# A change to a kernel

A Trainium2 kernel in raw Bass. Each change is traced through the code before it is run; then its result is given, and at the end why.

## The inputs

The reference program's inputs, by name, type and shape:

~~~text
x: float32 [8, 256, 160]
ctx_2048: float32 [8, 512, 256]
fside_S_0: float32 [256]
L0_xattn_Wq: float32 [160, 160]
L0_xattn_Wk: float32 [256, 160]
L0_xattn_Wv: float32 [256, 160]
L0_xattn_Wk_ip: float32 [256, 160]
L0_xattn_Wv_ip: float32 [256, 160]
L0_xattn_Wout: float32 [160, 160]
L0_xattn_bout: float32 [160]
L1_xattn_Wq: float32 [160, 160]
L1_xattn_Wk: float32 [160, 256]
L1_xattn_Wv: float32 [160, 256]
L1_xattn_Wk_ip: float32 [160, 256]
L1_xattn_Wv_ip: float32 [160, 256]
L1_xattn_Wo: float32 [160, 160]
L1_xattn_bo: float32 [160]
~~~

## The kernel

This version passes the check below. Parts that the changes do not touch are left out, as marked.

~~~python
from contextlib import ExitStack
import concourse.bass as bass
from concourse import mybir
F32 = mybir.dt.float32
BF16 = mybir.dt.bfloat16
ACT = mybir.ActivationFunctionType
ALU = mybir.AluOpType
AX = mybir.AxisListType.X
B, S, C, CD, L, T = 8, 256, 160, 256, 512, 77
H = 20
D = C // H
SCALE = float(D) ** -0.5
SEM_SCALE = 0.5
P = 128
LAYERS = 2
ITEMS = LAYERS * B
HG = 4
NG = H // HG
QT = S // P
KC = L // P
PARTS = 3
STACK = PARTS * PARTS * D
MROW = 96
MR = 2 * PARTS
KROWS = MROW + MR
RING = 10
FUSED = 4
VW = 32
IPC = 9
class Signal:
    def __init__(self, sem, per, unit=1):
        self.sem, self.per, self.unit = sem, per, unit
    def start(self, eng):
        eng.sem_inc(self.sem, self.per * self.unit)
# ... lines 35 to 45 stand in the diff
        def sb(name, shape, dt=F32):
            return ctx.enter_context(nc.sbuf_tensor(name, shape, dt))
        def sem(name):
            return ctx.enter_context(nc.semaphore(name))
        wkt = sb("wkt", [P, 2, 3 * P])
        wki = sb("wki", [P, 2, 3 * P])
        wvt = sb("wvt", [P, 2, LAYERS * C])
        wvi = sb("wvi", [P, 2, LAYERS * C])
        wq_sb = sb("wq_sb", [P, LAYERS, 2, 2 * P])
        wo_sb = sb("wo_sb", [P, LAYERS, NG, C])
# ... lines 56 to 64 stand in the diff
        qt32 = sb("qt32", [P, 2, S])
        gram = sb("gram", [T, L])
        e_txt = sb("e_txt", [P, QT, T])
# ... lines 68 to 70 left out
        ks = sb("ks", [P, NG, HG, L], BF16)
        qs = sb("qs", [P, NG, HG, S], BF16)
        vals = sb("vals", [P, LAYERS, B, KC + 1, C])
        vtile = sb("vtile", [P, NG, KC, HG, VW])
        probs = sb("probs", [P, RING, KC * S])
        sem_q = sb("sem_q", [P, QT, L - T])
        sem_k = sb("sem_k", [P, PARTS, KC * S], BF16)
        fused = sb("fused", [P, FUSED, L - T], BF16)
        mx = sb("mx", [P, NG, QT, 2, HG])
        mres = sb("mres", [P, QT, 2, HG])
# ... lines 81 to 87 stand in the diff
        q_parts = sb("q_parts", [P, PARTS, 2 * S], BF16)
        q_rest = sb("q_rest", [P, 2 * S])
        UNITS = ["k0", "krem", "q", "k1", "s0", "s1"]
# ... lines 91 to 95 left out
        bank = [ctx.enter_context(nc.psum_tensor(f"bank{i}", [P, 512], F32)) for i in range(2)]
        sc = [ctx.enter_context(nc.psum_tensor(f"by_key{i}", [P, 2, 512], F32)) for i in range(2)]
        pv_bank = ctx.enter_context(nc.psum_tensor("pv_bank", [P, 512], F32))
# ... lines 99 to 105 stand in the diff
        waited_pool = sem("waited_pool")
        waited_dve = sem("waited_dve")
# ... lines 108 to 119 stand in the diff
        m_split = Signal(sem("m_split"), 4 * NG)
        m_turned = Signal(sem("m_turned"), NG)
        m_row_out = Signal(sem("m_row_out"), NG)
        m_row_in = Signal(sem("m_row_in"), HG * NG, 16)
        s_ready = Signal(sem("s_ready"), H)
        probs_ready = Signal(sem("probs_ready"), H)
        v_placed = Signal(sem("v_placed"), NG)
        pv_ready = Signal(sem("pv_ready"), NG)
# ... lines 128 to 137 stand in the diff
        y_stored = Signal(sem("y_stored"), 2, 16)
        q1_mm = Signal(sem("q1_mm"), 1)
        q1_hi = Signal(sem("q1_hi"), 1)
# ... lines 141 to 159 stand in the diff
        block = ctx.enter_context(nc.Block())
        def passes(item):
            def run(eng):
                for layer in range(LAYERS):
# ... lines 164 to 166 left out
                        item(n, layer)
                    item(n0 + B - 1, layer)
# ... lines 169 to 209 stand in the diff
                        if load_next:
                            sp.wait_ge(products.sem, products.at(b, pe_job["v4"]))
# ... lines 212 to 214 left out
                    sp.wait_ge(split_done.sem, split_done.at(b, 2 * u + 2))
                    done = unit_stored[u].sem
                    src = parts[u]
# ... lines 218 to 223 stand in the diff
                            dst = k_stack[int(name[1]), b, r, :, 0:P, :]
                            sp.dma_start(dst.rearrange("i c k -> c i k"), src).then_inc(done, 16)
                        elif name == "krem":
                            for layer in range(LAYERS):
                                dst = k_stack[layer, b, r, :, P:C, :]
                                sp.dma_start(dst.rearrange("i c k -> c i k"),
                                             src[layer * CT:(layer + 1) * CT]).then_inc(done, 16)
                        else:
                            dst = q_stack[0, b, :, r, 0:P, :]
# ... lines 233 to 243 stand in the diff
                sp.dma_start(ks[0:STACK, g, :, :], k_stack[layer, b].rearrange(
                    "j i (d h) k -> (j i d) h k", d=D)[:, HG * g:HG * g + HG, :]).then_inc(kq_in[g].sem, 16)
# ... lines 246 to 258 left out
            def item(n, layer):
                b = n - layer * B
                edge = isinstance(n, int)
                last_of_layer = edge and b == B - 1
                nxt = None if edge and n == ITEMS - 1 else ((1, 0) if last_of_layer else (layer, b + 1))
                for g in range(NG):
# ... lines 265 to 270 stand in the diff
                            sp.wait_ge(q1_stored.sem, q1_stored.at(nxt[1], 6))
                        load_kq(*nxt, g - 1)
# ... lines 273 to 298 left out
            def store_y(n, layer):
                sp.wait_ge(y_ready.sem, y_ready.at(n, 2))
                dst = (x1_dram if layer == 0 else out)[n - layer * B]
# ... lines 302 to 305 left out
            sp.wait_ge(y_stored.sem, y_stored.at(ITEMS - 1, 2))
        @block.gpsimd
# ... lines 308 to 317 stand in the diff
                    pool.wait_ge(unit_stored[u].sem, unit_stored[u].at(b, 0))
                    pool.sem_inc(waited_pool, 1)
                    pool.tensor_copy(parts[u][:, 1, :], rest[u]).then_inc(split_done.sem, 1)
# ... lines 321 to 331 left out
            def split_max(n, g):
# ... lines 333 to 344 left out
                pool.wait_ge(m_split.sem, m_split.at(n, at + 2))
                pool.sem_inc(waited_pool, 1)
# ... lines 347 to 362 stand in the diff
            for g in range(NG - 1):
                place_values(0, 0, 0, g)
            split_max(0, 0)
            def item(n, layer):
                b = n - layer * B
                edge = isinstance(n, int)
                last_of_layer = edge and b == B - 1
                nxt = None if edge and n == ITEMS - 1 else ((1, 0) if last_of_layer else (layer, b + 1))
                for g in range(NG):
# ... lines 372 to 379 left out
                    if g >= 2 and nxt is not None:
                        pool.wait_ge(pv_ready.sem, pv_ready.at(n, g - 1))
                        place_values(n + 1, *nxt, g - 2)
                    if g == NG - 1 and nxt is not None:
# ... lines 384 to 392 stand in the diff
                        pool.sem_inc(waited_pool, 1)
                        pool.tensor_copy(q_parts[:, 1, :], q_rest[:, :]).then_inc(q1_split.sem, 1)
                        pool.wait_ge(q1_split.sem, q1_split.at(n - 1, 1))
# ... lines 396 to 407 stand in the diff
                        "v2": ("d", "s1_r", 0), "txt": ("d", "k0_r", 1), "v3": ("d", "krem_r", 1),
                        "v4": ("d", "q_r", 1), "pT": ("d", "k1_r", 1), "semq0": ("a", "gram", 1),
                        "semq1": ("a", "v0", 1), "s0": ("a", "v1", 1), "s1": ("a", "v2", 1)}[name]
                sig, jobs = (act_prep, act_job) if last[0] == "a" else (dve_prep, dve_job)
                pe.wait_ge(sig.sem, sig.at(b, jobs[last[1]] - (0 if last[2] else sig.per)))
            def done(mm):
                mm.then_inc(products.sem, 1)
            with pe.Fori(0, B) as b:
                def keys(name, cols):
                    o = pbank[(pe_job[name] - 1) % 8]
                    free_bank(b, name)
                    for w, ks_ in ((wkt, slice(0, T)), (wki, slice(T, L))):
                        for a in range(2):
                            mm = pe.matmul(o[:, ks_], w[:, a, cols], ctx_sb[:, a, ks_],
                                           start=(a == 0), stop=(a == 1))
                    done(mm)
                def values(i):
                    name = f"v{i}"
                    o = pbank[(pe_job[name] - 1) % 8][:, 0:LAYERS * C]
                    free_bank(b, name)
                    w = wvt if i == 0 else wvi
                    c = max(i - 1, 0)
                    for a in range(2):
                        mm = pe.matmul(o, ctx_sb[:, a, c * P:(c + 1) * P], w[:, a, :],
                                       start=(a == 0), stop=(a == 1))
                    done(mm)
                pe.wait_ge(ctx_in.sem, ctx_in.at(b, 2))
# ... lines 435 to 440 stand in the diff
                    pe.matmul(o[:, m, :], wq_sb[:, 0, 0, m * P:(m + 1) * P], x_sb[:, 0, :], start=True, stop=False)
                    mm = pe.matmul(o[:, m, :], wq_sb[0:CT, 0, 1, m * P:(m + 1) * P], x_sb[0:CT, 1, :],
# ... lines 443 to 467 left out
                pe.wait_ge(act_prep.sem, act_prep.at(b, act_job["pT"]))
# ... lines 469 to 472 left out
                for h in range(2):
                    free_bank(b, f"s{h}")
                    for c in range(2):
                        k = 2 * h + c
                        mm = pe.matmul(pbank[6 + h][:, c * S:(c + 1) * S], gram[:, k * P:(k + 1) * P],
                                       pT_txt[:, :], start=True, stop=True)
                    done(mm)
# ... lines 480 to 541 stand in the diff
                for m in range(2):
                    o = misc[:, m * S:(m + 1) * S]
                    pe.matmul(o, wq_sb[:, 1, 0, m * P:(m + 1) * P], y_sb[:, 0, :], start=True, stop=False)
                    mm = pe.matmul(o, wq_sb[0:CT, 1, 1, m * P:(m + 1) * P], y_sb[0:CT, 1, :],
# ... lines 546 to 577 stand in the diff
                        if g == 2 and q1_here(n, layer):
                            pe.wait_ge(q1_rest.sem, q1_rest.at(n - 1, 1))
# ... lines 580 to 599 stand in the diff
                    mm = pe.matmul(misc[0:c1 - c0, m * S:(m + 1) * S], wo_sb[:, 1, g, c0:c1],
                                   hs[:, g, :], start=(g == 0), stop=(g == NG - 1))
            mm.then_inc(y_mm.sem, 1)
        @block.scalar
# ... lines 604 to 610 stand in the diff
                    return pbank[(pe_job[name] - 1) % 8]
                def copy(name, dst, src, **kw):
                    return act.activation(dst, src, kw.pop("func", ACT.Copy), **kw).then_inc(act_prep.sem, 1)
# ... lines 614 to 616 left out
                def values(i):
                    act.wait_ge(products.sem, products.at(b, pe_job[f"v{i}"]))
                    keep = {"scale": rows_sb[:, i:i + 1]} if i < 2 else {}
                    copy("v", vals[:, :, bass.ds(b, 1), i, :].rearrange("p l a c -> p (l a) c"),
                         bank_of(f"v{i}")[:, 0:LAYERS * C].rearrange("p (l c) -> p l c", l=LAYERS), **keep)
# ... lines 622 to 632 left out
                act.wait_ge(products.sem, products.at(b, pe_job["gram"]))
# ... lines 634 to 640 left out
                for i in range(3, 5):
                    values(i)
                act.wait_ge(products.sem, products.at(b, pe_job["pT"]))
# ... lines 644 to 659 stand in the diff
                act.activation(mrow[:, :], misc[0:MR * HG, :].bitcast(BF16)[:, 0:S], ACT.Copy)\
                    .then_inc(m_row_out.sem, 1)
            def copy_pv(n, g):
                act.wait_ge(pv_ready.sem, pv_ready.at(n, g + 1))
                act.wait_ge(hs_ready.sem, hs_ready.at(n, g))
                act.activation(pv_sb[:, :], pv_bank[:, 0:S], ACT.Copy).then_inc(pv_copied.sem, 1)
            take_m_rows(0, 0)
# ... lines 667 to 674 stand in the diff
                        copy_pv(n - 1, NG - 1)
                    if g < NG - 1:
# ... lines 677 to 684 stand in the diff
                        act.activation(q_parts[:, 0, :], misc[:, :], ACT.Copy).then_inc(q1_hi.sem, 1)
            passes(item)(act)
            copy_pv(ITEMS - 1, NG - 1)
        @block.vector
# ... lines 689 to 695 stand in the diff
                def take_rest(u):
                    name = UNITS[u]
                    dve.wait_ge(act_prep.sem, act_prep.at(b, act_job[name + "_hi"]))
# ... lines 699 to 708 left out
                dve.wait_ge(act_prep.sem, act_prep.at(b, act_job["e1"]))
# ... lines 710 to 715 left out
                for t in range(QT):
                    dve.wait_ge(products.sem, products.at(b, pe_job[f"semq{t}"]))
# ... lines 718 to 743 stand in the diff
                dve.wait_ge(y_stored.sem, y_stored.at(n, 0))
                for m, rows in enumerate((P, CT)):
                    dve.scalar_tensor_tensor(out=y_sb[0:rows, m, :], in0=misc[0:rows, m * S:(m + 1) * S],
# ... lines 747 to 769 stand in the diff
                        dve.wait_ge(q1_hi.sem, q1_hi.at(n - 1, 1))
                        dve.wait_ge(q1_split.sem, q1_split.at(n - 1, 0))
                        dve.tensor_tensor(q_rest[:, :], misc[:, :], q_parts[:, 0, :], ALU.subtract)\
# ... lines 773 to 778 stand in the diff
           L1_xattn_Wv_ip, L1_xattn_Wo, L1_xattn_bo):
    import numpy as np
# ... lines 781 to 798 left out
    kind = np.zeros((MR, L), f)
    kind[:PARTS, :T] = -1
    kind[PARTS:, T:] = -1
    ones = np.zeros((P, KC, VW), f)
# ... lines 803 to 812 stand in the diff
    arrays = {
        "xT": np.asarray(x).transpose(0, 2, 1),
        "ctxT": np.asarray(ctx_2048).transpose(0, 2, 1),
        "mask": np.asarray(fside_S_0),
        "wk_text": side_by_side(L0_xattn_Wk, np.asarray(L1_xattn_Wk).T),
        "wk_ip": side_by_side(L0_xattn_Wk_ip, np.asarray(L1_xattn_Wk_ip).T),
        "wv_text": np.concatenate([np.asarray(L0_xattn_Wv), np.asarray(L1_xattn_Wv).T], axis=1),
        "wv_ip": np.concatenate([np.asarray(L0_xattn_Wv_ip), np.asarray(L1_xattn_Wv_ip).T], axis=1),
        "wq": wq,
        "wo": np.stack([by_value_rows(L0_xattn_Wout), by_value_rows(np.asarray(L1_xattn_Wo).T)]),
        "bo": np.stack([np.asarray(L0_xattn_bout), np.asarray(L1_xattn_bo)]),
# ... lines 824 to 830 stand in the diff
    nc = bacc.Bacc("TRN2", target_bir_lowering=False, num_devices=1)
    args = [nc.dram_tensor(k, v.shape, mybir.dt.from_np(v.dtype), kind="ExternalInput").ap()
# ... lines 833 to 837 left out
~~~

## The check

Each version is built for the chip and then run in the instruction-level simulator with its race detector on. The run must end, and the outputs must be finite and agree with the reference within bounds. A version can fail by a data race, a semaphore race, a deadlock, NaN or inf, wrong values, a read of memory that it has not written, or a refusal by the build. The simulator fills memory that was never written with NaN and refuses most reads of bytes that still belong to an earlier tile.

## Change 1, to the kernel above

~~~diff
--- before.py
+++ after.py
@@ -35,11 +35,12 @@
     def at(self, turn, count):
         return turn * (self.per * self.unit) + (self.per + count) * self.unit
 def build(nc, xT, ctxT, mask, wk_text, wk_ip, wv_text, wv_ip, wq, wo, bo,
-          ident, key_kind, value_ones, den_of, first_rows, out):
+          ident, key_kind, value_ones, den_pick, first_rows, out):
     k_stack = nc.dram_tensor("k_stack", (LAYERS, B, PARTS, PARTS, D * H, L), BF16, kind="Internal").ap()
     q_stack = nc.dram_tensor("q_stack", (LAYERS, B, PARTS, PARTS, D * H, S), BF16, kind="Internal").ap()
     sem_q_dram = nc.dram_tensor("sem_q_dram", (B, P, QT, L - T), F32, kind="Internal").ap()
     sem_k_dram = nc.dram_tensor("sem_k_dram", (B, P, PARTS, KC * S), BF16, kind="Internal").ap()
+    sem_k32_dram = nc.dram_tensor("sem_k32_dram", (B, P, KC * S), F32, kind="Internal").ap()
     x1_dram = nc.dram_tensor("x1_dram", (B, C, S), F32, kind="Internal").ap()
     CT = C - P
     with ExitStack() as ctx:
@@ -56,9 +57,9 @@
         bo_sb = sb("bo_sb", [P, LAYERS, 2])
         id_f = sb("id_f", [P, P])
         id_b = sb("id_b", [P, P], BF16)
-        den_sb = sb("den_sb", [P, P])
+        pick_sb = sb("pick_sb", [P, 2 * HG])
         rows_sb = sb("rows_sb", [P, 2])
-        mask_sb = sb("mask_sb", [P, S])
+        mask_sb = sb("mask_sb", [P, LAYERS, QT])
         ctx_sb = sb("ctx_sb", [P, 2, L])
         x_sb = sb("x_sb", [P, 2, S])
         kt32 = sb("kt32", [P, 2, T])
@@ -81,7 +82,9 @@
         mpart = sb("mpart", [P, QT, 2, PARTS, HG], BF16)
         mrow = sb("mrow", [MR * HG, S], BF16)
         pv_sb = sb("pv_sb", [P, S])
-        inv = sb("inv", [P, S])
+        inv = sb("inv", [P, QT, HG, 2])
+        inv_wide = sb("inv_wide", [P, QT, HG, VW])
+        sem_k32 = sb("sem_k32", [P, KC * S])
         hs = sb("hs", [P, NG, S])
         res = sb("res", [P, 2, S])
         y_sb = sb("y_sb", [P, 2, S])
@@ -99,7 +102,8 @@
         misc = ctx.enter_context(nc.psum_tensor("misc", [P, 512], F32))
         pbank = [sc[0][:, 0, :], sc[0][:, 1, :], sc[1][:, 0, :], sc[1][:, 1, :],
                  bank[0][:, :], bank[1][:, :], pv_bank[:, :], misc[:, :]]
-        consts_in = sem("consts_in")
+        keys_in = sem("keys_in")
+        weights_in = sem("weights_in")
         init_done = sem("init_done")
         kinds_in = sem("kinds_in")
         id_b_ready = sem("id_b_ready")
@@ -108,12 +112,13 @@
         ctx_in = Signal(sem("ctx_in"), 2, 16)
         x_in = Signal(sem("x_in"), 2, 16)
         products = Signal(sem("products"), 16)
-        act_prep = Signal(sem("act_prep"), 18)
+        act_prep = Signal(sem("act_prep"), 20)
         dve_prep = Signal(sem("dve_prep"), 13)
         split_done = Signal(sem("split_done"), 12)
         unit_stored = [Signal(sem(f"stored_{u}"), k, 16) for u, k in zip(UNITS, (3, 6, 6, 3, 1, 1))]
         sem_q_stored = Signal(sem("sem_q_stored"), 1, 16)
-        prep_signals = [ctx_in, x_in, products, act_prep, dve_prep, split_done, sem_q_stored, *unit_stored]
+        sem_k32_stored = Signal(sem("sem_k32_stored"), 1, 16)
+        prep_signals = [ctx_in, x_in, products, act_prep, dve_prep, split_done, sem_q_stored, sem_k32_stored, *unit_stored]
         kq_in = [Signal(sem(f"kq_in{g}"), 2, 16) for g in range(NG)]
         a_ready = Signal(sem("a_ready"), 2 * H)
         a_taken = Signal(sem("a_taken"), 2 * H)
@@ -128,10 +133,12 @@
         pv_copied = Signal(sem("pv_copied"), NG)
         den_ready = Signal(sem("den_ready"), NG)
         inv_ready = Signal(sem("inv_ready"), NG)
-        hs_unmasked = Signal(sem("hs_unmasked"), NG)
+        inv_widened = Signal(sem("inv_widened"), NG)
+        scale_ready = Signal(sem("scale_ready"), NG)
+        s_added = Signal(sem("s_added"), 2 * NG)
         hs_ready = Signal(sem("hs_ready"), NG)
         sem_q_in = Signal(sem("sem_q_in"), 1, 16)
-        sem_k_in = Signal(sem("sem_k_in"), 1, 16)
+        sem_k_in = Signal(sem("sem_k_in"), 2, 16)
         res_in = Signal(sem("res_in"), 2, 16)
         y_mm = Signal(sem("y_mm"), 1)
         y_ready = Signal(sem("y_ready"), 2)
@@ -141,19 +148,19 @@
         q1_rest = Signal(sem("q1_rest"), 1)
         q1_split = Signal(sem("q1_split"), 2)
         q1_stored = Signal(sem("q1_stored"), 6, 16)
-        pe_signals = [a_ready, m_turned, s_ready, pv_ready, den_ready, y_mm, q1_mm, products]
+        pe_signals = [a_ready, m_turned, s_ready, pv_ready, den_ready, scale_ready, y_mm, q1_mm, products]
         act_signals = [act_prep, m_row_out, probs_ready, pv_copied, q1_hi]
-        dve_signals = [dve_prep, a_taken, inv_ready, y_ready, q1_rest]
-        pool_signals = [split_done, m_split, v_placed, hs_unmasked, hs_ready, q1_split]
-        dma_signals = [ctx_in, x_in, *unit_stored, sem_q_stored, *kq_in, m_row_in, sem_q_in, sem_k_in,
+        dve_signals = [dve_prep, a_taken, s_added, inv_ready, hs_ready, y_ready, q1_rest]
+        pool_signals = [split_done, m_split, v_placed, inv_widened, q1_split]
+        dma_signals = [ctx_in, x_in, *unit_stored, sem_q_stored, sem_k32_stored, *kq_in, m_row_in, sem_q_in, sem_k_in,
                        res_in, y_stored, q1_stored]
-        N_CONST = 7 + 5 * LAYERS + HG
+        N_WEIGHTS = 6 + 5 * LAYERS
         pe_job = {n: i + 1 for i, n in enumerate(
             ["k0", "krem", "q", "k1", "gram", "v0", "v1", "v2",
              "txt", "v3", "v4", "pT", "semq0", "semq1", "s0", "s1"])}
         act_job = {n: i + 1 for i, n in enumerate(
             ["k0_32", "k0_hi", "krem_32", "krem_hi", "q_32", "q_hi", "k1_hi", "gram", "v0", "v1", "v2",
-             "e0", "e1", "v3", "v4", "pT", "s0_hi", "s1_hi"])}
+             "e0", "e1", "v3", "v4", "pT", "s0_32", "s0_hi", "s1_32", "s1_hi"])}
         dve_job = {n: i + 1 for i, n in enumerate(
             ["k0_r", "krem_r", "q_r", "k1_r", "max", "nmax", "rsum", "p0", "p1", "semq0", "semq1",
              "s0_r", "s1_r"])}
@@ -169,41 +176,37 @@
             return run
         def q1_here(n, layer):
             return (layer == 0 and not (isinstance(n, int) and n == 0)) or (isinstance(n, int) and n == B)
+        def made(layer, j):
+            return (2, 1, 4, 3)[j] if layer == 0 else j + 1
         def y_here(n):
             return not (isinstance(n, int) and n == 0)
         @block.sync
         def _(sp):
             for s in dma_signals:
                 s.start(sp)
-            def const(dst, src):
-                sp.dma_start(dst, src).then_inc(consts_in, 16)
-            const(wkt[:, :, :], wk_text.rearrange("(a p) c -> p a c", p=P))
-            const(wki[:, :, :], wk_ip.rearrange("(a p) c -> p a c", p=P))
+            def load_batch(b):
+                sp.dma_start(ctx_sb[:, 0, :], ctxT[b, 0:P, :]).then_inc(ctx_in.sem, 16)
+                sp.dma_start(ctx_sb[:, 1, :], ctxT[b, P:CD, :]).then_inc(ctx_in.sem, 16)
+                sp.dma_start(x_sb[:, 0, :], xT[b, 0:P, :]).then_inc(x_in.sem, 16)
+                sp.dma_start(x_sb[0:CT, 1, :], xT[b, P:C, :]).then_inc(x_in.sem, 16)
+            def const(dst, src, arrived=weights_in):
+                sp.dma_start(dst, src).then_inc(arrived, 16)
+            const(wkt[:, :, :], wk_text.rearrange("(a p) c -> p a c", p=P), keys_in)
+            const(wki[:, :, :], wk_ip.rearrange("(a p) c -> p a c", p=P), keys_in)
+            load_batch(0)
             for layer in range(LAYERS):
                 const(wq_sb[:, layer, 0, :], wq[layer, 0:P, :])
                 const(wq_sb[0:CT, layer, 1, :], wq[layer, P:C, :])
             const(wvt[:, :, :], wv_text.rearrange("(a p) c -> p a c", p=P))
             const(wvi[:, :, :], wv_ip.rearrange("(a p) c -> p a c", p=P))
             const(id_f[:, :], ident)
-            const(den_sb[:, :], den_of)
             const(rows_sb[:, :], first_rows)
+            const(pick_sb[:, :], den_pick)
             for layer in range(LAYERS):
                 const(wo_sb[:, layer, :, :], wo[layer])
                 const(bo_sb[:, layer, 0:1], bo[layer, 0:P].rearrange("(p a) -> p a", a=1))
                 const(bo_sb[0:CT, layer, 1:2], bo[layer, P:C].rearrange("(p a) -> p a", a=1))
-            sp.wait_ge(init_done, 4)
-            for j in range(HG):
-                const(mask_sb[VW * j + IPC:VW * j + IPC + D, :],
-                      mask.rearrange("(a s) -> a s", a=1).broadcast_to((D, S)))
-            for g in range(NG):
-                for j in range(HG):
-                    sp.dma_start(ks[MROW:KROWS, g, j, :], key_kind).then_inc(kinds_in, 16)
-                    sp.dma_start(vtile[:, g, :, j, :], value_ones).then_inc(kinds_in, 16)
-            def load_batch(b):
-                sp.dma_start(ctx_sb[:, 0, :], ctxT[b, 0:P, :]).then_inc(ctx_in.sem, 16)
-                sp.dma_start(ctx_sb[:, 1, :], ctxT[b, P:CD, :]).then_inc(ctx_in.sem, 16)
-                sp.dma_start(x_sb[:, 0, :], xT[b, 0:P, :]).then_inc(x_in.sem, 16)
-                sp.dma_start(x_sb[0:CT, 1, :], xT[b, P:C, :]).then_inc(x_in.sem, 16)
+            const(mask_sb[:, 0, :], mask.rearrange("(t p) -> p t", p=P))
             def store_batch(b, load_next):
                 for u, name in enumerate(UNITS):
                     if name == "s0":
@@ -218,6 +221,8 @@
                     if name in ("s0", "s1"):
                         h = int(name[1])
                         sp.dma_start(sem_k_dram[b, :, :, h * L:(h + 1) * L], src).then_inc(done, 16)
+                        if name == "s1":
+                            sp.dma_start(sem_k32_dram[b], sem_k32[:, :]).then_inc(sem_k32_stored.sem, 16)
                         continue
                     for r in range(PARTS):
                         if name in ("k0", "k1"):
@@ -233,11 +238,15 @@
                             sp.dma_start(dst.rearrange("j c k -> c j k"), src[:, :, 0:S]).then_inc(done, 16)
                             dst = q_stack[0, b, :, r, P:C, :]
                             sp.dma_start(dst.rearrange("j c k -> c j k"), src[0:CT, :, S:2 * S]).then_inc(done, 16)
-            load_batch(0)
             with sp.Fori(0, B - 1) as b:
                 store_batch(b, True)
             store_batch(B - 1, False)
-            for s in (*unit_stored, sem_q_stored):
+            sp.wait_ge(init_done, 5)
+            for g in range(NG):
+                for j in range(HG):
+                    sp.dma_start(ks[MROW:KROWS, g, j, :], key_kind).then_inc(kinds_in, 16)
+                    sp.dma_start(vtile[:, g, :, j, :], value_ones).then_inc(kinds_in, 16)
+            for s in (*unit_stored, sem_q_stored, sem_k32_stored):
                 sp.wait_ge(s.sem, s.at(B - 1, s.per))
             sp.wait_ge(kinds_in, 2 * H * 16)
             def load_kq(layer, b, g):
@@ -265,6 +274,8 @@
                     if g == 0 and layer == 0:
                         sp.wait_ge(s_ready.sem, s_ready.at(n, 0))
                         sp.dma_start(sem_k[:, :, :], sem_k_dram[b]).then_inc(sem_k_in.sem, 16)
+                        sp.wait_ge(s_added.sem, s_added.at(n, 0))
+                        sp.dma_start(sem_k32[:, :], sem_k32_dram[b]).then_inc(sem_k_in.sem, 16)
                     if g >= 1 and nxt is not None:
                         sp.wait_ge(s_ready.sem, s_ready.at(n, HG * g))
                         if g == 1 and nxt[0] == 1:
@@ -308,10 +319,11 @@
         def _(pool):
             for s in pool_signals:
                 s.start(pool)
-            pool.memset(mask_sb[:, :], 1.0).then_inc(init_done, 1)
+            pool.memset(mask_sb[:, 1, :], 1.0).then_inc(init_done, 1)
+            pool.memset(gram[:, 0:T], 0.0).then_inc(init_done, 1)
             pool.memset(ks[:, :, :, :], 0.0).then_inc(init_done, 1)
             pool.memset(qs[:, :, :, :], 0.0).then_inc(init_done, 1)
-            pool.memset(gram[:, 0:T], 0.0).then_inc(init_done, 1)
+            pool.memset(inv_wide[:, :, :, :], 0.0).then_inc(init_done, 1)
             with pool.Fori(0, B) as b:
                 for u, name in enumerate(UNITS):
                     pool.wait_ge(dve_prep.sem, dve_prep.at(b, dve_job[name + "_r"]))
@@ -347,16 +359,16 @@
                 pool.tensor_copy(part(1), r1).then_inc(s, 1)
                 pool.wait_ge(m_split.sem, m_split.at(n, at + 3))
                 pool.tensor_tensor(part(2), r1, part(1), ALU.subtract).then_inc(s, 1)
-            def normalise(n, layer, g):
+            def widen(n, layer, g):
                 pool.wait_ge(inv_ready.sem, inv_ready.at(n, g + 1))
-                pool.wait_ge(y_mm.sem, y_mm.at(n, 0))
-                pool.tensor_tensor(hs[:, g, :], pv_sb[:, :], inv[:, :], ALU.mult)\
-                    .then_inc((hs_unmasked if layer == 0 else hs_ready).sem, 1)
-                if layer == 0:
-                    pool.wait_ge(hs_unmasked.sem, hs_unmasked.at(n, g + 1))
-                    pool.wait_ge(consts_in, N_CONST * 16)
-                    pool.tensor_tensor(hs[:, g, :], hs[:, g, :], mask_sb[:, :], ALU.mult)\
-                        .then_inc(hs_ready.sem, 1)
+                pool.wait_ge(scale_ready.sem, scale_ready.at(n, g))
+                pool.sem_inc(waited_pool, 1)
+                shape = (P, QT, HG, IPC)
+                pool.tensor_copy(inv_wide[:, :, :, 0:IPC], inv[:, :, :, 0:1].broadcast_to(shape))
+                pool.tensor_tensor(inv_wide[:, :, :, IPC:2 * IPC], inv[:, :, :, 1:2].broadcast_to(shape),
+                                   mask_sb[:, layer, :].rearrange("p (t a b) -> p t a b", a=1, b=1)
+                                   .broadcast_to(shape), ALU.mult).then_inc(inv_widened.sem, 1)
+            pool.wait_ge(weights_in, N_WEIGHTS * 16)
             for s in (act_prep,):
                 pool.wait_ge(s.sem, s.at(B - 1, act_job["s1_hi"]))
             pool.wait_ge(kinds_in, 2 * H * 16)
@@ -384,9 +396,9 @@
                         pool.wait_ge(pv_ready.sem, pv_ready.at(n, NG - 1))
                         place_values(n + 1, *nxt, NG - 2)
                     if g > 0:
-                        normalise(n, layer, g - 1)
+                        widen(n, layer, g - 1)
                     elif not (edge and n == 0):
-                        normalise(n - 1, 0 if edge and n == B else layer, NG - 1)
+                        widen(n - 1, 0 if edge and n == B else layer, NG - 1)
                     if g == 1 and q1_here(n, layer):
                         pool.wait_ge(q1_rest.sem, q1_rest.at(n - 1, 1))
                         pool.wait_ge(q1_stored.sem, q1_stored.at(n - 1, 0))
@@ -396,12 +408,12 @@
                         pool.tensor_tensor(q_parts[:, 2, :], q_rest[:, :], q_parts[:, 1, :],
                                            ALU.subtract).then_inc(q1_split.sem, 1)
             passes(item)(pool)
-            normalise(ITEMS - 1, 1, NG - 1)
+            widen(ITEMS - 1, 1, NG - 1)
         @block.tensor
         def _(pe):
             for s in pe_signals:
                 s.start(pe)
-            pe.wait_ge(consts_in, N_CONST * 16)
+            pe.wait_ge(keys_in, 2 * 16)
             def free_bank(b, name):
                 last = {"k0": ("a", "e1", 0), "krem": ("a", "v3", 0), "q": ("a", "v4", 0), "k1": ("a", "pT", 0),
                         "gram": ("d", "semq0", 0), "v0": ("d", "semq1", 0), "v1": ("d", "s0_r", 0),
@@ -435,6 +447,7 @@
                 keys("k0", slice(0, P))
                 keys("krem", slice(2 * P, 3 * P))
                 free_bank(b, "q")
+                pe.wait_ge(weights_in, N_WEIGHTS * 16)
                 pe.wait_ge(x_in.sem, x_in.at(b, 2))
                 o = pbank[2].rearrange("p (a s) -> p a s", a=2)
                 for m in range(2):
@@ -480,62 +493,78 @@
             pe.wait_ge(dve_prep.sem, dve_prep.at(B - 1, dve_prep.per))
             pe.wait_ge(act_prep.sem, act_prep.at(B - 1, act_prep.per))
             pe.wait_ge(id_b_ready, 1)
-            def by_query(n, g, j):
-                if j == 0:
+            def by_query(n, g, i):
+                if i == 0:
                     pe.wait_ge(kq_in[g].sem, kq_in[g].at(n, 2))
-                for t in range(QT):
-                    i = 2 * HG * g + 2 * j + t
-                    pe.wait_ge(a_taken.sem, a_taken.at(n, i - 1))
-                    pe.matmul(bank[t][:, :], qs[0:MROW, g, j, t * P:(t + 1) * P], ks[0:MROW, g, j, :],
-                              start=True, stop=True).then_inc(a_ready.sem, 1)
+                j, t = divmod(i, QT)
+                pe.wait_ge(a_taken.sem, a_taken.at(n, 2 * HG * g + i - 1))
+                pe.matmul(bank[t][:, :], qs[0:MROW, g, j, t * P:(t + 1) * P], ks[0:MROW, g, j, :],
+                          start=True, stop=True).then_inc(a_ready.sem, 1)
             def by_key(n, layer, g, j):
                 h = HG * g + j
                 o = sc[j % 2]
-                if j == 0:
+                here = layer == 0 and j % 2 == 0
+                if made(layer, j) == 1:
                     pe.wait_ge(m_row_in.sem, m_row_in.at(n, HG * (g + 1)))
-                    if g == 0 and layer == 0:
-                        pe.wait_ge(sem_k_in.sem, sem_k_in.at(n, 1))
-                pe.wait_ge(probs_ready.sem, probs_ready.at(n, h - 1))
+                if g == 0 and here and j == 0:
+                    pe.wait_ge(sem_k_in.sem, sem_k_in.at(n, 2))
+                if layer == 0 and j % 2:
+                    pe.wait_ge(s_added.sem, s_added.at(n, 2 * g + j // 2))
+                else:
+                    pe.wait_ge(probs_ready.sem, probs_ready.at(n, h - 1))
                 for half_ in range(2):
                     for c in range(2):
                         k = 2 * half_ + c
                         mm = pe.matmul(o[:, half_, c * S:(c + 1) * S], ks[0:KROWS, g, j, k * P:(k + 1) * P],
-                                       qs[0:KROWS, g, j, :], start=(layer == 1 or c == 0), stop=(layer == 1),
-                                       skip_group_check=(layer == 0))
-                    if layer == 0:
+                                       qs[0:KROWS, g, j, :], start=(not here or c == 0), stop=not here,
+                                       skip_group_check=here)
+                    if here:
                         for i in range(PARTS):
                             mm = pe.matmul(o[:, half_, :], id_b[:, :], sem_k[:, i, half_ * L:(half_ + 1) * L],
                                            start=False, stop=(i == PARTS - 1), skip_group_check=True)
                 mm.then_inc(s_ready.sem, 1)
-            def times_values(n, g):
-                pe.wait_ge(probs_ready.sem, probs_ready.at(n, HG * (g + 1)))
-                pe.wait_ge(inv_ready.sem, inv_ready.at(n, g))
-                pe.wait_ge(v_placed.sem, v_placed.at(n, g + 1))
-                for c in range(KC):
+            def times_values(n, g, chunks):
+                if 0 in chunks:
+                    pe.wait_ge(probs_ready.sem, probs_ready.at(n, HG * (g + 1)))
+                    pe.wait_ge(hs_ready.sem, hs_ready.at(n, g))
+                    pe.wait_ge(v_placed.sem, v_placed.at(n, g + 1))
+                for c in chunks:
                     for j in range(HG):
                         mm = pe.matmul(pv_bank[VW * j:VW * (j + 1), 0:S], vtile[:, g, c, j, :],
                                        probs[:, (HG * g + j) % RING, c * S:(c + 1) * S],
                                        start=(c == 0), stop=(c == KC - 1))
-                mm.then_inc(pv_ready.sem, 1)
+                if KC - 1 in chunks:
+                    mm.then_inc(pv_ready.sem, 1)
             def denominators(n, g):
                 pe.wait_ge(pv_copied.sem, pv_copied.at(n, g + 1))
-                pe.matmul(pv_bank[:, S:2 * S], den_sb[:, :], pv_sb[:, :], start=True, stop=True)\
-                    .then_inc(den_ready.sem, 1)
-            def turn_max(n, g, after=None):
+                for t in range(QT):
+                    mm = pe.matmul(pv_bank[:, S + t * 2 * HG:S + (t + 1) * 2 * HG], pv_sb[:, t * P:(t + 1) * P],
+                                   pick_sb[:, :], start=True, stop=True)
+                mm.then_inc(den_ready.sem, 1)
+            def turn_inverses(n, g):
+                pe.wait_ge(inv_widened.sem, inv_widened.at(n, g + 1))
+                for t in range(QT):
+                    mm = pe.transpose(pv_bank[:, S + t * P:S + (t + 1) * P],
+                                      inv_wide[:, t, :, :].rearrange("p h r -> p (h r)"), id_f[:, :])
+                mm.then_inc(scale_ready.sem, 1)
+            def turn_max(n, g):
                 pe.wait_ge(m_split.sem, m_split.at(n, 4 * (g + 1)))
                 pe.wait_ge(m_row_out.sem, m_row_out.at(n, g))
                 for t in range(QT):
                     mm = pe.transpose(misc[0:MR * HG, :].bitcast(BF16)[:, t * P:(t + 1) * P],
                                       mpart[:, t, :, :, :].rearrange("p a b c -> p (a b c)"), id_b[:, :])
                 mm.then_inc(m_turned.sem, 1)
-            def project_out(n, layer):
-                pe.wait_ge(hs_ready.sem, hs_ready.at(n, NG))
-                pe.wait_ge(m_row_out.sem, m_row_out.at(n + 1, 2))
-                for m, (c0, c1) in enumerate(((0, P), (P, C))):
-                    for g in range(NG):
-                        mm = pe.matmul(misc[0:c1 - c0, m * S:(m + 1) * S], wo_sb[:, layer, g, c0:c1],
-                                       hs[:, g, :], start=(g == 0), stop=(g == NG - 1))
-                mm.then_inc(y_mm.sem, 1)
+            def project_out(n, layer, steps):
+                if 0 in steps:
+                    pe.wait_ge(hs_ready.sem, hs_ready.at(n, NG))
+                    pe.wait_ge(m_row_out.sem, m_row_out.at(n + 1, 2))
+                for step in steps:
+                    m, g = divmod(step, NG)
+                    c0, c1 = ((0, P), (P, C))[m]
+                    mm = pe.matmul(misc[0:c1 - c0, m * S:(m + 1) * S], wo_sb[:, layer, g, c0:c1],
+                                   hs[:, g, :], start=(g == 0), stop=(g == NG - 1))
+                if 2 * NG - 1 in steps:
+                    mm.then_inc(y_mm.sem, 1)
             def project_q1(n):
                 pe.wait_ge(y_ready.sem, y_ready.at(n, 2))
                 pe.wait_ge(m_row_out.sem, m_row_out.at(n + 1, 3))
@@ -546,32 +575,39 @@
                                    start=False, stop=True)
                 mm.then_inc(q1_mm.sem, 1)
             for g in range(2):
-                for j in range(HG):
-                    by_query(0, g, j)
+                for i in range(QT * HG):
+                    by_query(0, g, i)
             turn_max(0, 0)
             def item(n, layer):
-                b = n - layer * B
                 edge = isinstance(n, int)
                 final = edge and n == ITEMS - 1
+                heads = (1, 0, 3, 2) if layer == 0 else (0, 1, 2, 3)
                 for g in range(NG):
                     ahead = (n, g + 2) if g + 2 < NG else (None if final else (n + 1, g + 2 - NG))
                     before = (n, g - 1) if g > 0 else (None if edge and n == 0 else (n - 1, NG - 1))
-                    def a(j):
+                    def a(i):
                         if ahead is not None:
-                            by_query(*ahead, j)
+                            by_query(*ahead, i)
+                    def values(*chunks):
+                        if before:
+                            times_values(*before, chunks)
                     if g == 0:
                         a(0)
+                        values(0, 1)
                         a(1)
-                        if before:
-                            times_values(*before)
-                        by_key(n, layer, g, 0)
-                        by_key(n, layer, g, 1)
+                        values(2, 3)
+                        by_key(n, layer, g, heads[0])
+                        a(2)
+                        by_key(n, layer, g, heads[1])
                     else:
-                        by_key(n, layer, g, 0)
+                        by_key(n, layer, g, heads[0])
                         a(0)
-                        by_key(n, layer, g, 1)
+                        by_key(n, layer, g, heads[1])
                         a(1)
-                        times_values(*before)
+                        values(0, 1)
+                        a(2)
+                        values(2, 3)
+                    a(3)
                     if g < NG - 1:
                         if g == 1 and y_here(n):
                             pe.wait_ge(y_ready.sem, y_ready.at(n - 1, 2))
@@ -580,20 +616,29 @@
                         turn_max(n, g + 1)
                     elif not final:
                         turn_max(n + 1, 0)
-                    by_key(n, layer, g, 2)
-                    a(2)
+                    by_key(n, layer, g, heads[2])
+                    a(4)
                     if before:
                         denominators(*before)
-                    by_key(n, layer, g, 3)
-                    a(3)
+                    by_key(n, layer, g, heads[3])
+                    a(5)
+                    if before:
+                        turn_inverses(*before)
+                    a(6)
                     if g == 0 and y_here(n):
-                        project_out(n - 1, 0 if edge and n == B else layer)
+                        out_layer = 0 if edge and n == B else layer
+                        project_out(n - 1, out_layer, range(0, NG))
+                        a(7)
+                        project_out(n - 1, out_layer, range(NG, 2 * NG))
+                    else:
+                        a(7)
                     if g == 1 and q1_here(n, layer):
                         project_q1(n - 1)
             passes(item)(pe)
             n = ITEMS - 1
-            times_values(n, NG - 1)
+            times_values(n, NG - 1, range(KC))
             denominators(n, NG - 1)
+            turn_inverses(n, NG - 1)
             pe.wait_ge(hs_ready.sem, hs_ready.at(n, NG))
             for m, (c0, c1) in enumerate(((0, P), (P, C))):
                 for g in range(NG):
@@ -604,7 +649,7 @@
         def _(act):
             for s in act_signals:
                 s.start(act)
-            act.wait_ge(consts_in, N_CONST * 16)
+            act.wait_ge(weights_in, N_WEIGHTS * 16)
             act.activation(id_b[:, :], id_f[:, :], ACT.Copy).then_inc(id_b_ready, 1)
             with act.Fori(0, B) as b:
                 def bank_of(name):
@@ -644,16 +689,22 @@
                 copy("pT", pT_txt[:, :], bank_of("pT")[0:T, 0:S])
                 for h in range(2):
                     act.wait_ge(products.sem, products.at(b, pe_job[f"s{h}"]))
+                    act.wait_ge(sem_k32_stored.sem, sem_k32_stored.at(b, 0))
+                    copy("s32", sem_k32[:, h * L:(h + 1) * L], bank_of(f"s{h}"))
                     high_part(4 + h)
             for s in unit_stored:
                 act.wait_ge(s.sem, s.at(B - 1, s.per))
             act.wait_ge(split_done.sem, split_done.at(B - 1, split_done.per))
-            def exponentials(n, g, j):
+            def exponentials(n, layer, g, j):
                 h = HG * g + j
-                act.wait_ge(s_ready.sem, s_ready.at(n, h + 1))
-                act.wait_ge(pv_ready.sem, pv_ready.at(n, (h - RING) // HG + 1))
-                act.activation(probs[:, h % RING, :], sc[j % 2][:, :, :].rearrange("p a b -> p (a b)"),
-                               ACT.Exp, scale=SCALE).then_inc(probs_ready.sem, 1)
+                if layer == 0 and j % 2:
+                    act.wait_ge(s_added.sem, s_added.at(n, 2 * g + j // 2 + 1))
+                    src = probs[:, h % RING, :]
+                else:
+                    act.wait_ge(s_ready.sem, s_ready.at(n, HG * g + made(layer, j)))
+                    act.wait_ge(pv_ready.sem, pv_ready.at(n, (h - RING) // HG + 1))
+                    src = sc[j % 2][:, :, :].rearrange("p a b -> p (a b)")
+                act.activation(probs[:, h % RING, :], src, ACT.Exp, scale=SCALE).then_inc(probs_ready.sem, 1)
             def take_m_rows(n, g):
                 act.wait_ge(m_turned.sem, m_turned.at(n, g + 1))
                 act.wait_ge(m_row_in.sem, m_row_in.at(n, HG * g))
@@ -667,8 +718,8 @@
             def item(n, layer):
                 edge = isinstance(n, int)
                 for g in range(NG):
-                    exponentials(n, g, 0)
-                    exponentials(n, g, 1)
+                    exponentials(n, layer, g, 0)
+                    exponentials(n, layer, g, 1)
                     if g > 0:
                         copy_pv(n, g - 1)
                     elif not (edge and n == 0):
@@ -677,8 +728,8 @@
                         take_m_rows(n, g + 1)
                     elif not (edge and n == ITEMS - 1):
                         take_m_rows(n + 1, 0)
-                    exponentials(n, g, 2)
-                    exponentials(n, g, 3)
+                    exponentials(n, layer, g, 2)
+                    exponentials(n, layer, g, 3)
                     if g == 1 and q1_here(n, layer):
                         act.wait_ge(q1_mm.sem, q1_mm.at(n - 1, 1))
                         act.wait_ge(q1_stored.sem, q1_stored.at(n - 1, 0))
@@ -689,7 +740,7 @@
         def _(dve):
             for s in dve_signals:
                 s.start(dve)
-            dve.wait_ge(consts_in, N_CONST * 16)
+            dve.wait_ge(weights_in, N_WEIGHTS * 16)
             with dve.Fori(0, B) as b:
                 def bank_of(name):
                     return pbank[(pe_job[name] - 1) % 8]
@@ -718,26 +769,39 @@
                     dve.tensor_copy(sem_q[:, t, :], bank_of(f"semq{t}")[:, 0:L - T]).then_inc(dve_prep.sem, 1)
                 for u in range(4, 6):
                     take_rest(u)
-            def maxima(n, layer, g, j):
-                if layer == 0 and g == 0 and j == 0:
+            def maxima(n, layer, g, i):
+                j, t = divmod(i, QT)
+                if layer == 0 and g == 0 and i == 0:
                     dve.wait_ge(sem_q_in.sem, sem_q_in.at(n, 1))
-                for t in range(QT):
-                    i = 2 * HG * g + 2 * j + t
-                    dve.wait_ge(a_ready.sem, a_ready.at(n, i + 1))
-                    dve.tensor_reduce(mx[:, g, t, 0, j:j + 1], bank[t][:, 0:T], AX, ALU.max)
-                    if layer == 0:
-                        dve.wait_ge(a_taken.sem, a_taken.at(n, i + 1 - FUSED))
-                        dve.sem_inc(waited_dve, 1)
-                        dve.tensor_tensor_reduce(fused[:, i % FUSED, :], bank[t][:, T:L], sem_q[:, t, :], 1.0,
-                                                 -3.0e38, ALU.add, ALU.max, mx[:, g, t, 1, j:j + 1])\
-                            .then_inc(a_taken.sem, 1)
-                    else:
-                        dve.tensor_reduce(mx[:, g, t, 1, j:j + 1], bank[t][:, T:L], AX, ALU.max)\
-                            .then_inc(a_taken.sem, 1)
+                i += 2 * HG * g
+                dve.wait_ge(a_ready.sem, a_ready.at(n, i + 1))
+                dve.tensor_reduce(mx[:, g, t, 0, j:j + 1], bank[t][:, 0:T], AX, ALU.max)
+                if layer == 0:
+                    dve.wait_ge(a_taken.sem, a_taken.at(n, i + 1 - FUSED))
+                    dve.sem_inc(waited_dve, 1)
+                    dve.tensor_tensor_reduce(fused[:, i % FUSED, :], bank[t][:, T:L], sem_q[:, t, :], 1.0,
+                                             -3.0e38, ALU.add, ALU.max, mx[:, g, t, 1, j:j + 1])\
+                        .then_inc(a_taken.sem, 1)
+                else:
+                    dve.tensor_reduce(mx[:, g, t, 1, j:j + 1], bank[t][:, T:L], AX, ALU.max)\
+                        .then_inc(a_taken.sem, 1)
             def invert(n, g):
                 dve.wait_ge(den_ready.sem, den_ready.at(n, g + 1))
-                dve.wait_ge(hs_ready.sem, hs_ready.at(n, g))
-                dve.reciprocal(inv[:, :], pv_bank[:, S:2 * S]).then_inc(inv_ready.sem, 1)
+                dve.wait_ge(inv_widened.sem, inv_widened.at(n, g))
+                dve.reciprocal(inv[:, :, :, :].rearrange("p t h k -> p (t h k)"),
+                               pv_bank[:, S:S + QT * 2 * HG]).then_inc(inv_ready.sem, 1)
+            def normalise(n, g):
+                dve.wait_ge(scale_ready.sem, scale_ready.at(n, g + 1))
+                dve.tensor_tensor(hs[:, g, :], pv_sb[:, :], pv_bank[:, S:2 * S], ALU.mult)\
+                    .then_inc(hs_ready.sem, 1)
+            def add_semantic(n, g, j):
+                h = HG * g + j
+                if g == 0 and j == 1:
+                    dve.wait_ge(sem_k_in.sem, sem_k_in.at(n, 2))
+                dve.wait_ge(s_ready.sem, s_ready.at(n, HG * g + made(0, j)))
+                dve.wait_ge(pv_ready.sem, pv_ready.at(n, (h - RING) // HG + 1))
+                dve.tensor_tensor(probs[:, h % RING, :], sc[1][:, :, :].rearrange("p a b -> p (a b)"),
+                                  sem_k32[:, :], ALU.add).then_inc(s_added.sem, 1)
             def finish(n, layer):
                 dve.wait_ge(y_mm.sem, y_mm.at(n, 1))
                 dve.wait_ge(res_in.sem, res_in.at(n, 2))
@@ -747,23 +811,30 @@
                                              scalar=bo_sb[0:rows, layer, m:m + 1], in1=res[0:rows, m, :],
                                              op0=ALU.add, op1=ALU.add).then_inc(y_ready.sem, 1)
             for g in range(2):
-                for j in range(HG):
-                    maxima(0, 0, g, j)
+                for i in range(QT * HG):
+                    maxima(0, 0, g, i)
             def item(n, layer):
                 edge = isinstance(n, int)
                 final = edge and n == ITEMS - 1
                 next_layer = 1 if edge and n == B - 1 else layer
                 for g in range(NG):
                     ahead = (n, layer, g + 2) if g + 2 < NG else (None if final else (n + 1, next_layer, g + 2 - NG))
-                    for j in range(HG - 1):
-                        if ahead is not None:
-                            maxima(*ahead, j)
-                    if g > 0:
-                        invert(n, g - 1)
-                    elif not (edge and n == 0):
-                        invert(n - 1, NG - 1)
-                    if ahead is not None:
-                        maxima(*ahead, HG - 1)
+                    before = (n, g - 1) if g > 0 else (None if edge and n == 0 else (n - 1, NG - 1))
+                    def a(*which):
+                        for i in which:
+                            if ahead is not None:
+                                maxima(*ahead, i)
+                    a(0)
+                    if layer == 0:
+                        add_semantic(n, g, 1)
+                    a(1, 2, 3, 4)
+                    if layer == 0:
+                        add_semantic(n, g, 3)
+                    if before:
+                        invert(*before)
+                    a(5, 6, 7)
+                    if before:
+                        normalise(*before)
                     if g == 0 and y_here(n):
                         finish(n - 1, 0 if edge and n == B else layer)
                     if g == 1 and q1_here(n, layer):
@@ -773,6 +844,7 @@
                             .then_inc(q1_rest.sem, 1)
             passes(item)(dve)
             invert(ITEMS - 1, NG - 1)
+            normalise(ITEMS - 1, NG - 1)
             finish(ITEMS - 1, 1)
 def kernel(x, ctx_2048, fside_S_0, L0_xattn_Wq, L0_xattn_Wk, L0_xattn_Wv, L0_xattn_Wk_ip, L0_xattn_Wv_ip,
            L0_xattn_Wout, L0_xattn_bout, L1_xattn_Wq, L1_xattn_Wk, L1_xattn_Wv, L1_xattn_Wk_ip,
@@ -803,10 +875,10 @@
     ones[:T, 0, D] = 1
     ones[T:, 0, IPC + D] = 1
     ones[:, 1:, IPC + D] = 1
-    den_of = np.zeros((P, P), f)
-    for m in range(P):
-        r = m % VW
-        den_of[m - r + (IPC + D if IPC <= r <= IPC + D else D), m] = 1
+    den_pick = np.zeros((P, HG, 2), f)
+    for h in range(HG):
+        den_pick[VW * h + D, h, 0] = 1
+        den_pick[VW * h + IPC + D, h, 1] = 1
     first_rows = np.zeros((P, 2), f)
     first_rows[:T, 0] = 1
     first_rows[T:, 1] = 1
@@ -824,7 +896,7 @@
         "ident": np.eye(P, dtype=f),
         "key_kind": kind.astype(mybir.dt.np(BF16)),
         "value_ones": ones,
-        "den_of": den_of,
+        "den_pick": den_pick.reshape(P, 2 * HG),
         "first_rows": first_rows,
     }
     arrays = {k: np.ascontiguousarray(v) for k, v in arrays.items()}
~~~

### Trace

1. Hunks, in order.
- Arguments: `den_of` becomes `den_pick`; `sem_k32_dram` is new.
- SBUF: `pick_sb`, a small `mask_sb`, a small `inv`, plus new `inv_wide` and `sem_k32`.
- Semaphores: `consts_in` splits into `keys_in` and `weights_in`. `act_prep` goes to 20. `sem_k32_stored`, `inv_widened`, `scale_ready` and `s_added` are new; `sem_k_in` goes to 2.
- SP: constants reordered, kinds loads moved after the batch stores, `sem_k32` stored and reloaded.
- Pool: memsets reordered, `normalise` replaced by `widen`.
- PE: `by_query` per index, heads reordered in layer 0, `times_values` and `project_out` split, `turn_inverses` added.
- ACT: `s0_32`, `s1_32`, and `exponentials` reading `probs` for odd layer-0 heads.
- DVE: `maxima` per index, `add_semantic`, `normalise`, a new order in `item`.
- Host: `den_pick` array.

2. Constant counts. Two DMAs go to `keys_in`, matching `2 * 16`. On `weights_in`: 4 for `wq`, 5 for `wvt`, `wvi`, `id_f`, `rows_sb`, `pick_sb`, 6 for `wo`/`bo`, 1 for the mask, which is 16 = `6 + 5 * LAYERS`. The mask DMA writes `[:, 0, :]` and the memset `[:, 1, :]`, so they are disjoint. Five memsets increment `init_done`, and SP waits for 5 before the kinds loads. The counts close.

3. Is the memset of `gram[:, 0:T]` still ordered before PE reads `gram`? Earlier, the constants that PE awaited included mask DMAs issued after `sp.wait_ge(init_done, 4)`. Now `weights_in` carries no such order. The PE read is `gram[:, k * P:(k + 1) * P]` for `s0`; the shown waits before it name `act_prep`. The lines around the ACT write of `gram` and the PE lines before `pT` are left out and may hold a wait on `init_done`. This stays a possible race, not an established one.

4. `sem_k32` in preparation. ACT copies `s0_32` then `s0_hi`, `s1_32` then `s1_hi`; SP stores at `s1` after `split_done.at(b, 12)`, which follows `s1_r`, which follows `s1_hi`. ACT waits `sem_k32_stored.at(b, 0)` before overwriting. The columns `h * L` cover 1024 floats, the same layout as flattened `sc[1]`. The reload waits `s_added.at(n, 0)`, that is every add of earlier items. Closed.

5. Layer-0 heads. PE makes 1, 0, 3, 2; `made(0, j)` gives 2, 1, 4, 3, in agreement. Head 3 reuses `sc[1]` after `s_added.at(n, 2g + 1)`, the add for head 1. Head 2 reuses `sc[0]` after `probs_ready.at(n, 4g + 1)`, the exponential of head 0. The add takes one PSUM input and one SBUF input, as the Trainium skill's PSUM page requires of VectorE. For the ring slot, head 1 at g = 0 waits `pv_ready.at(n, -2)`: its slot was last used by head 11 of the item before, in group 2, whose product is the third. That matches.

6. `pv_bank`. Products write columns 0:S. `denominators` waits `pv_copied`, and `turn_inverses` waits `inv_widened`, which follows the reciprocal's read. `normalise` reads columns S:2S, and the next product waits `hs_ready.at(n, g)`. PE therefore cannot write that bank during the read. `inv_wide` columns 18:32 come from the memset, ordered by `init_done`, `kinds_in` and Pool's own wait on `kinds_in`. Closed.

7. Interleaving of `by_query` with DVE, in a group with g > 0. PE: a(0), a(1), a(2), a(3), then a(4), `denominators`, a(5), `turn_inverses`, a(6), a(7). DVE: a(0), add, a(1..4), add, `invert`, a(5, 6, 7), `normalise`.
- `invert` needs `den_ready`, which PE gives before a(5).
- a(5) needs index 5, which PE issues before `turn_inverses`.
- Pool's `widen` needs only `inv_ready` and an earlier `scale_ready`.
- a(6) on PE needs `a_taken` of index 4, reached before `invert`; a(7) needs index 5.
- `normalise` comes last and needs `scale_ready`, which PE gave before a(6).

No cycle appears for g > 0.

8. The same interleaving at g = 0 with n = 1, where `y_here(n)` holds. After a(6), PE runs `project_out(n - 1, out_layer, range(0, NG))` and only then `a(7)`. The first call has 0 in `steps`, so it meets `pe.wait_ge(hs_ready.sem, hs_ready.at(n, NG))` with n = 0. `hs_ready` has `per` 5, so the target is 0 * 5 + (5 + 5) = 10.

9. Who brings `hs_ready` to 10? Start gives 5. The only incrementing line is DVE's `normalise`, once per group. During item 0 the groups g = 1..4 normalise groups 0..3, giving 9. The tenth is `normalise(0, 4)`, which is `before` at item 1, g = 0.

10. Can DVE reach that call? At item 1, g = 0 it runs `a(5, 6, 7)` first, then `normalise(*before)`. `ahead` is `(1, layer, 2)`, so index 7 is a real job. `maxima` waits `a_ready.at(1, 2 * 8 + 7 + 1)`, that is 24 within the item. The 24th increment comes from `by_query(1, 2, 7)`, which is PE's `a(7)`. Index 7 has no other issuer: the preamble loop covers only groups 0 and 1 of item 0.

11. Could PE pass the wait some other way? PE executes its stream in program order, and a blocked wait holds `a(7)` behind it. `Pool` no longer increments `hs_ready`: `hs_unmasked` and Pool's `normalise` are gone, and `dve_signals` now lists `hs_ready`. DVE cannot run `normalise` ahead of the earlier `a_ready` wait. So PE waits for `normalise(0, 4)`, DVE waits for `by_query(1, 2, 7)`, and neither proceeds. `scale_ready` for that group is already given, so nothing else is lacking. The cycle does not depend on timing.

12. The remaining places. The split `project_out` accumulates m = 0 then m = 1 in separate columns of `misc`, and the `by_query` between them targets `bank[1]`, so the sums would be intact. `den_pick` reshaped to [P, 8] matches the order (h, k) in `inv`. The transposes use float32 `id_f` into float32 PSUM, and 2 * 128 columns fit S:2S.

13. Ranking. The circular wait between PE and DVE at group 0 of item 1 is certain on every schedule. The order of the `gram` memset against the PE read is earlier in time but only possible, since deciding lines are left out. The forecast is that the run stops in a deadlock, with PE at `hs_ready` and DVE at `a_ready`.

Verdict before the run: it deadlocks (chance of passing: 3 in 100).

### Result

The version was refused by the build.

~~~text
ValueError: Your last dimension for mask ap.ap=[[1, 128], [128, 2]] isn't contiguous! This results in O(n) DMAs for 1 element each. Fix or silence with `dma_start(..., allow_slow_non_contiguous=True)` or `with nc.allow_non_contiguous_dma(reason=...)`, which add [1, 1] padding
  line 907, in kernel: build(nc, *args, out)
  line 183, in build: @block.sync
  line 209, in _: const(mask_sb[:, 0, :], mask.rearrange("(t p) -> p t", p=P))
  line 193, in const: sp.dma_start(dst, src).then_inc(arrived, 16)
~~~

## Trying a fix

The message comes from `const(mask_sb[:, 0, :], mask.rearrange("(t p) -> p t", p=P))`. The source pattern `[[1, 128], [128, 2]]` puts `t` last, with a step of 128 elements, so each element is a run of its own. The change introduced this layout. The repair can supply each partition's two values side by side; laying the mask out on the host keeps one DMA and 16 counts of 16 in `weights_in`. No other printed new load has such a source.

Steps 8 to 11 establish a second fault behind the refusal: `normalise` must precede index 7 on DVE, which keeps the split of `project_out`. Step 3 leaves the `gram` memset possibly unordered, since `weights_in` no longer follows `init_done`; PE therefore waits for all five memsets.

~~~diff
--- before.py
+++ after.py
@@ -207,5 +207,5 @@
                 const(bo_sb[:, layer, 0:1], bo[layer, 0:P].rearrange("(p a) -> p a", a=1))
                 const(bo_sb[0:CT, layer, 1:2], bo[layer, P:C].rearrange("(p a) -> p a", a=1))
-            const(mask_sb[:, 0, :], mask.rearrange("(t p) -> p t", p=P))
+            const(mask_sb[:, 0, :], mask)
             def store_batch(b, load_next):
                 for u, name in enumerate(UNITS):
@@ -484,4 +484,5 @@
                     done(pe.matmul(pbank[4 + t][:, 0:L - T], pT_txt[:, t * P:(t + 1) * P], gram[:, T:L],
                                    start=True, stop=True))
+                pe.wait_ge(init_done, 5)
                 for h in range(2):
                     free_bank(b, f"s{h}")
@@ -833,7 +834,8 @@
                     if before:
                         invert(*before)
-                    a(5, 6, 7)
+                    a(5, 6)
                     if before:
                         normalise(*before)
+                    a(7)
                     if g == 0 and y_here(n):
                         finish(n - 1, 0 if edge and n == B else layer)
@@ -886,5 +888,5 @@
         "xT": np.asarray(x).transpose(0, 2, 1),
         "ctxT": np.asarray(ctx_2048).transpose(0, 2, 1),
-        "mask": np.asarray(fside_S_0),
+        "mask": np.asarray(fside_S_0).reshape(QT, P).T,
         "wk_text": side_by_side(L0_xattn_Wk, np.asarray(L1_xattn_Wk).T),
         "wk_ip": side_by_side(L0_xattn_Wk_ip, np.asarray(L1_xattn_Wk_ip).T),
~~~

The host array becomes [P, QT] and `np.ascontiguousarray` makes its last dimension contiguous, with element t * P + p at [p, t] as before. `normalise` then needs only `scale_ready`, given before PE's a(6), so `hs_ready` reaches 10 without a(7). The wait for 5 on `init_done` counts every increment, and Pool's memsets wait for nothing from PE. What may remain is a race or an ordering fault in left-out lines, since the refusal kept the rest of a large change from running. Chance of passing: 77 in 100.

The patched version passed the check.

The run confirms that the patched version builds and passes; it was not run on a chip. The host layout cures the refusal. Neither the new order around `normalise` nor the wait on `init_done` was tested alone, and whether `gram` needed that wait rests on left-out lines. Waiting for all five memsets orders PE behind more than the one of `gram`. Issuing PE's `a(7)` before the first `project_out` would also break the cycle, at the cost of the split.

## Why change 1 failed

The rule is the builder's own: in raw Bass, as here, a DMA whose last dimension is strided is refused unless the call or its context allows otherwise, and neither does here. The Trainium skill's page on DMA gives the cost behind it: a strided last dimension lowers to one descriptor per element, and the advice is to rearrange.

Before the change, the mask was read through `mask.rearrange("(a s) -> a s", a=1).broadcast_to((D, S))`, whose last dimension runs through S contiguous elements.

On a chip. The build refuses this version, so no program exists and nothing reaches a chip.

The trace in hindsight. What step 2 says is true, but it stopped short: it counted the mask DMA and checked that `[:, 0, :]` and `[:, 1, :]` are disjoint, but never formed the source pattern, which the printed code gives. Build legality of that new operand was assumed.

The cycle of steps 8 to 11 follows from the printed lines but was not run, since the build refused first. Step 13's forecast that the run stops in a deadlock was therefore false: a refusal while building comes before any schedule. The patched version lacks the cycle, because DVE now runs `normalise` between `a(5, 6)` and `a(7)`.

The possible race on `gram` in step 3 was not run either and stays undecided, as the step said. The patched version orders the memset ahead of PE's read in any case.

To carry over. When a change gives a DMA a new rearranged access pattern, write out its [step, count] pairs and check that the last dimension has step 1, or that the call or its context allows otherwise, before tracing any semaphore; a build refusal precedes every deadlock at run time.
